# A change to a kernel

A Trainium2 kernel in raw Bass. Each change is traced through the code before it is run; then its result is given, and at the end why.

## The inputs

From the reference program:

~~~python
kernel_name = 'mk_macaron_d1_jaxref_r8_966a44'
_drawn_inputs = setup_inputs
def setup_inputs(seed: int=0):
    np.random.seed(seed)
    _w = jnp.asarray
    def _L0_attn_setup():
        import jax, jax.numpy as jnp
        import numpy as np
        HIDDEN = 256
        KEY_DIM = 256
        NUM_HEADS = 16
        EPS = 1e-05
        def rms_norm(x, w, eps=EPS):
            ms = jnp.mean(x * x, axis=-1, keepdims=True)
            return x * jax.lax.rsqrt(ms + eps) * w
        key = jax.random.key(seed)
        ks = jax.random.split(key, 6)
        bound = 1.0 / np.sqrt(HIDDEN)
        x = jax.random.normal(ks[0], (2, 256, HIDDEN), dtype=jnp.float32)
        rms_w = jnp.ones((HIDDEN,), dtype=jnp.float32)
        Wq = jax.random.uniform(ks[1], (HIDDEN, KEY_DIM), jnp.float32, -bound, bound)
        Wk = jax.random.uniform(ks[2], (HIDDEN, KEY_DIM), jnp.float32, -bound, bound)
        Wv = jax.random.uniform(ks[3], (HIDDEN, KEY_DIM), jnp.float32, -bound, bound)
        Wo = jax.random.uniform(ks[4], (KEY_DIM, HIDDEN), jnp.float32, -bound, bound)
        return {'x': x, 'rms_w': rms_w, 'Wq': Wq, 'Wk': Wk, 'Wv': Wv, 'Wo': Wo}
    _L0_attn_in = _L0_attn_setup()
    def _L0_ffn_setup():
        import jax, jax.numpy as jnp
        import numpy as np
        B, S, D, FF, E = (4, 256, 256, 1024, 2)
        key = jax.random.key(seed)
        k0, k1, k2, k3, k4 = jax.random.split(key, 5)
        s = 0.02
        return {'hidden_states': jax.random.normal(k0, (B, S, D), jnp.float32), 'gate_w': jax.random.normal(k1, (E, D), jnp.float32) * s, 'w_gate': jax.random.normal(k2, (E, FF, D), jnp.float32) * s, 'w_up': jax.random.normal(k3, (E, FF, D), jnp.float32) * s, 'w_down': jax.random.normal(k4, (E, D, FF), jnp.float32) * s}
    _L0_ffn_in = _L0_ffn_setup()
    _d = {'L0_attn_x': _L0_attn_in['x'], 'L0_attn_rms_w': _L0_attn_in['rms_w'], 'L0_attn_Wq': _L0_attn_in['Wq'], 'L0_attn_Wk': _L0_attn_in['Wk'], 'L0_attn_Wv': _L0_attn_in['Wv'], 'L0_attn_Wo': _L0_attn_in['Wo'], 'L0_ffn_gate_w': _L0_ffn_in['gate_w'], 'L0_ffn_w_gate': _L0_ffn_in['w_gate'], 'L0_ffn_w_up': _L0_ffn_in['w_up'], 'L0_ffn_w_down': _L0_ffn_in['w_down']}
    _x0 = _d['L0_attn_x']
    _d['L0_attn_x'] = jax.random.normal(jax.random.fold_in(jax.random.key(seed), 1), (8, 512, 256), dtype=_x0.dtype)
    del _x0
    return _d
def setup_inputs(seed=0):
    import zlib
    import numpy as np
    out = dict(_drawn_inputs(seed))
    spreads = {'L0_attn_rms_w': (1.0, 0.6)}
    factors = {'L0_attn_Wq': 8.0,
     'L0_attn_Wk': 8.0,
     'L0_attn_Wv': 2.836,
     'L0_attn_Wo': 2.777,
     'L0_ffn_gate_w': 5.196,
     'L0_ffn_w_gate': 3.817,
     'L0_ffn_w_up': 3.774,
     'L0_ffn_w_down': 3.773}
    for name, (base, spread) in spreads.items():
        noise = np.random.default_rng([zlib.crc32(name.encode()), seed]).standard_normal(out[name].shape)
        drawn = base * np.exp(spread * noise) if base else spread * noise
        out[name] = jnp.asarray(drawn.astype(out[name].dtype))
    for name, factor in factors.items():
        out[name] = (out[name] * factor).astype(out[name].dtype)
    return out
~~~

## The kernel

This version passes the check below. Parts that the changes do not touch are left out, as marked.

~~~python
from contextlib import ExitStack
import concourse.bass as bass
from concourse import mybir
F32 = mybir.dt.float32
F32R = mybir.dt.float32r
BF16 = mybir.dt.bfloat16
F16 = mybir.dt.float16
I32 = mybir.dt.int32
ALU = mybir.AluOpType
ACT = mybir.ActivationFunctionType
AX = mybir.AxisListType
P = 128
B, S, D = 8, 512, 256
E, FF = 2, 1024
H = 16
HD = D // H
T = S // P
KB = D // P
# ... lines 19 to 26 left out
VW = 3 * HD + 1
HALVES = 2
HH = H // HALVES
GROUPS = 4
# ... lines 31 to 50 stand in the diff
KINDS = len(S_FILLS)
FILLS = KINDS * PAIRS
PARTS = B * GROUPS
PROJ = [("q", 0), ("k", 0), ("v", 0), ("v", 1), ("q", 1), ("k", 1)]
NP = len(PROJ)
# ... lines 56 to 67 stand in the diff
REST_LAG = 1.7
QK_IN_AT = [-22, -16, -14, -14]
# ... lines 70 to 116 stand in the diff
    for b in range(B):
        first = GROUPS * b
        norm = [("stats", b, 0), ("stats", b, 1), ("rstd", b), ("norm", b), ("transpose", b, "attn", 0),
                ("transpose", b, "attn", 1)]
        for where, stage in zip(NORM_AT, norm):
# ... lines 122 to 127 left out
        for where, stage in zip(OUT_AT, out):
            put(part_at(first, where), *stage)
    for p in range(PARTS):
        put(part_at(p, QK_IN_AT[p % GROUPS]), "qk_in", p)
        for f in range(FILLS):
            put(part_at(p, f * FILL_POINTS), "scores", p, f)
            at = part_at(p, SOFTMAX_AT + (f + 0.5) * FILL_POINTS)
# ... lines 135 to 144 left out
        self.eng, self.sem, self.n = eng, sem, 0
# ... lines 146 to 149 left out
def macaron(nc, x, rms_w, gate_w, w_gate, w_up, w_down, w_attn, out):
    with ExitStack() as ctx:
        def sb(name, shape, dt):
            return ctx.enter_context(nc.sbuf_tensor(name, shape, dt))
        def bank(name):
            return ctx.enter_context(nc.psum_tensor(name, [P, S], F32))
        def sem(name):
            return ctx.enter_context(nc.semaphore(name))
        def sems(name, n):
            return [sem(f"{name}{i}") for i in range(n)]
        w16 = sb("w16", [P, E * WE], F16)
        wd16 = sb("wd16", [P, E * DE], F16)
        wa_hi = sb("wa_hi", [P, KB, 4 * D], F32R)
        wa_lo = sb("wa_lo", [P, KB, 4 * D], F32R)
        x_buf = [sb(f"x_buf{n}", [P, T, D], F32) for n in range(XBUFS)]
# ... lines 165 to 171 stand in the diff
        xt_lo = sb("xt_lo", [P, KB, S], F32R)
        hid = sb("hid", [P, 2, S], F32)
        h_hi = sb("h_hi", [P, 2, S], F16)
# ... lines 175 to 177 left out
        v_parts = [sb(f"v_parts{n}", [P, T, H, VW], BF16) for n in range(2)]
# ... lines 179 to 186 left out
        upper = sb("upper", [P, P], BF16)
        ones = sb("ones", [P, P], BF16)
# ... lines 189 to 212 left out
        l_minus_mean = sb("l_minus_mean", [P, T], F32)
        dlogit = sb("dlogit", [P, T], F32)
# ... lines 215 to 229 stand in the diff
        w_exp = sb("w_exp", [1, 2], I32)
        w_two = sb("w_two", [1, 2], I32)
        w_two16 = sb("w_two16", [1, 2], BF16)
        w_scale = sb("w_scale", [P, 2, 2], F32)
# ... lines 234 to 236 left out
        ps_s, ps_st, ps_m = bank("ps_s"), bank("ps_st"), bank("ps_m")
# ... lines 238 to 241 left out
        x_sorted = [nc.dram_tensor(f"x_sorted{n}", [PLACES, 2 * D], F16, kind="Internal").ap() for n in range(2)]
        y_sorted = [nc.dram_tensor(f"y_sorted{n}", [PLACES, D], F32, kind="Internal").ap() for n in range(2)]
        w_in = sems("w_in", PIECES)
        small_in, x_in, x_out = sem("small_in"), sems("x_in", B), sems("x_out", B)
        max_saved, max_in = sem("max_saved"), sem("max_in")
        qk_saved, qk_loaded = sems("qk_saved", HALVES), sems("qk_loaded", GROUPS)
# ... lines 248 to 256 stand in the diff
        l_dlogit, l_exp, l_prefix, l_pos = sem("l_dlogit"), sem("l_exp"), sem("l_prefix"), sem("l_pos")
        stats_done, rstd_done, res_scale_done = sem("stats_done"), sem("rstd_done"), sem("res_scale_done")
        xn_ready = sem("xn_ready")
        t_done, xt_hi_done, xt_lo_done = sem("t_done"), sem("xt_hi_done"), sem("xt_lo_done")
        g_done, u_done, tanh_done = sem("g_done"), sem("u_done"), sem("tanh_done")
        gated, h_done = sem("gated"), sem("h_done")
        h_hi_done, h_lo_done = sem("h_hi_done"), sem("h_lo_done")
        down_done, y_copied, x_updated = sem("down_done"), sem("y_copied"), sem("x_updated")
        proj_done, part1_done, rest_done, part2_done, part3_done = (
            sem("proj_done"), sem("part1_done"), sem("rest_done"), sem("part2_done"), sem("part3_done"))
# ... lines 267 to 272 left out
        def flat(ap):
            return ap.rearrange("p a b -> p (a b)")
# ... lines 275 to 278 left out
        raw, stage, split = [], [], []
# ... lines 280 to 294 left out
        for kb in range(KB):
# ... lines 296 to 300 left out
        def x_of(b):
            return x_buf[b % XBUFS]
        sets = {st[1:3]: n for n, st in enumerate([st for st in order if st[0] == "transpose" and st[3] == 0])}
        free, last = {}, None
        for st in order:
            if st[0] in ("transpose", "proj", "out_proj", "row_max", "l_prefix", "w_scale"):
                free[st] = last
                last = {"transpose": lambda b, kind, kb: (xt_lo_done, 2 * sets[b, kind] + kb + 1),
# ... lines 309 to 322 stand in the diff
            def batch_view(ap, b):
                return ap[b].rearrange("(i p) d -> p i d", p=P)
# ... lines 325 to 339 stand in the diff
                what = st[0]
                if what == "x_load":
                    b = st[1]
                    if b >= XBUFS:
                        sp.wait_ge(x_out[b - XBUFS], 16)
                    elif b >= 3:
                        sp.wait_ge(w_ready, PIECES)
# ... lines 347 to 362 stand in the diff
                    kind, g = PROJ[m]
                    c = "qk".index(kind)
                    sp.wait_ge(part3_done, NP * b + m + 1)
                    sp.dma_start(qk_scratch[2 * g + c].rearrange("r h d t -> (h d) r t"),
                                 qk_parts[:, c]).then_inc(qk_saved[g], 16)
                elif what == "qk_in":
# ... lines 369 to 371 left out
                    sp.wait_ge(qk_saved[g], 32 * (b + 1))
# ... lines 373 to 384 left out
                elif what == "row_max":
# ... lines 386 to 388 left out
                    sp.wait_ge(max_parts_done, p + 1)
                    sp.dma_start(max_scratch[g].rearrange("r i h s -> (i h) r s"), max_parts[:]).then_inc(max_saved, 16)
                    sp.wait_ge(max_saved, 16 * (p + 1))
# ... lines 392 to 395 left out
            for b in range(B):
                sp.wait_ge(x_out[b], 16)
# ... lines 398 to 422 stand in the diff
                what = st[0]
                if what == "l_rstd":
                    n = st[1]
                    pool.wait_ge(l_stats, n + 1)
# ... lines 427 to 432 left out
                    pool.tensor_tensor(l_shift[:], l_scale[:], l_minus_mean[:], ALU.mult).then_inc(l_rstd, 1)
# ... lines 434 to 436 left out
                    pool.tensor_tensor(xs[:, :, 1, :], xn_f[:], xs[:, :, 0, :], ALU.subtract).then_inc(l_lo, 1)
                elif what == "l_scatter":
# ... lines 439 to 466 stand in the diff
                    b = st[1]
                    pool.wait_ge(stats_done, b + 1)
# ... lines 469 to 473 left out
                    pool.tensor_tensor(shifts[:, 1], scales[:, 1], minus_mean[:], ALU.mult).then_inc(rstd_done, 1)
# ... lines 475 to 493 left out
                                       ALU.subtract).then_inc(lo_pool_done, 1)
        @block.scalar
# ... lines 496 to 502 stand in the diff
                    if w < GU_PIECES + DOWN_PIECES:
                        of = w // GU_PIECES
                        act.wait_ge(w_scale_done, of + 1)
                        scale = w_scale[:, of, 0:1]
                    act.activation(split[w][0], stage[w], ACT.Copy, scale=scale).then_inc(w_hi_done, 1)
                elif what == "l_norm":
                    n = st[1]
                    act.wait_ge(l_rstd, n + 1)
# ... lines 511 to 517 stand in the diff
                    ins.then_inc(l_xn, 1)
                elif what == "l_split":
                    n = st[1]
                    act.wait_ge(l_xn, n + 1)
                    if n:
                        act.wait_ge(scattered, 64 * n)
                    act.activation(xs[:, :, 0, :], xn_f[:], ACT.Copy).then_inc(l_hi, 1)
                elif what == "l_exp":
                    n = st[1]
                    act.wait_ge(l_dlogit, n + 1)
                    act.activation(e_abs[:], neg_abs[:], ACT.Exp, scale=1.0 / XSCALE).then_inc(l_exp, 1)
                elif what == "gate" and st[2] == KB - 1:
                    u = st[1]
# ... lines 531 to 536 stand in the diff
                elif what == "h_split":
                    u = st[1]
# ... lines 539 to 541 left out
                    act.activation(h_hi[:, u % 2], hid[:, u % 2, :], ACT.Copy).then_inc(h_hi_done, 1)
                elif what == "y_out":
                    g = st[1]
                    act.wait_ge(down_done, 2 * g + 2)
                    if g >= 2:
                        act.wait_ge(y_saved[g % 2], 16 * (g // 2))
# ... lines 548 to 557 stand in the diff
                    act.wait_ge(rstd_done, b + 1)
                    if b:
                        act.wait_ge(part3_done, NP * b)
                    else:
                        act.wait_ge(w_ready, GU_PIECES + DOWN_PIECES)
# ... lines 563 to 566 left out
                elif what == "transpose":
# ... lines 568 to 573 left out
                    act.activation(xt_hi[:, kb, :], ps_m[:], ACT.Copy, scale=scale).then_inc(xt_hi_done, 1)
                elif what == "proj":
                    b, m = st[1:]
                    kind, g = PROJ[m]
# ... lines 578 to 584 stand in the diff
                                       ps_m[:].rearrange("p (i h d) -> p i h d", i=2, h=H),
# ... lines 586 to 614 left out
        def _(dve):
            link = Links(dve, dve_link)
            dve.wait_ge(small_in, 32)
            dve.tensor_tensor(w_diff[:], o_buf[:, 0, :], o_buf[:, 1, :], ALU.subtract).then_inc(diff_ready, 1)
# ... lines 619 to 635 stand in the diff
                    link(dve.tensor_scalar(w_exp[:, 0:1], w_exp[:, 0:1], -1, 268, ALU.mult, ALU.add))
                    link(dve.tensor_scalar(w_exp[:, 0:1], w_exp[:, 0:1], 240, None, ALU.min))
                    link(dve.tensor_scalar(w_exp[:, 1:2], w_exp[:, 0:1], -1, 254, ALU.mult, ALU.add))
                    link(dve.tensor_scalar(w_two[:], w_exp[:], 23, None, ALU.logical_shift_left))
                    dve.tensor_copy(w_two16[:], w_two[:].bitcast(F32)).then_inc(w_two_done, 1)
# ... lines 641 to 652 left out
                    dve.wait_ge(w_scale_done, k + 1)
                elif what == "w_split":
# ... lines 655 to 660 left out
                    else:
                        ins = dve.tensor_tensor(split[w][1], stage[w], split[w][0].bitcast(F32), ALU.subtract)
# ... lines 663 to 669 stand in the diff
                        dve.wait_ge(x_in[b], 16)
                    for i in halves[part]:
                        ins = dve.bn_stats(l_bn6[:, i, :], x_of(b)[:, i, :])
                    if part:
                        link(ins)
                        if n:
                            dve.wait_ge(l_rstd, n)
                        for i in range(T):
                            ins = dve.bn_aggr(l_mean_var[:, i, :], l_bn6[:, i, :])
                        ins.then_inc(l_stats, 1)
                elif what == "l_dlogit":
# ... lines 681 to 685 left out
                    if n:
                        dve.wait_ge(l_prefix, n)
# ... lines 688 to 696 stand in the diff
                    n = st[1]
                    r = n % ROUTES
                    dve.wait_ge(l_dlogit, n + 1)
# ... lines 700 to 708 stand in the diff
                    dve.wait_ge(l_exp, n + 1)
                    link(dve.tensor_scalar(prob[:], e_abs[:], 1.0, y_scale[:], ALU.add, ALU.mult))
# ... lines 711 to 717 stand in the diff
                                                       scalar=coef[n % ROUTES][:, i:i + 1], in1=x_of(b)[:, i, :],
                                                       op0=ALU.mult, op1=ALU.add)
                    ins.then_inc(x_updated, 1)
                elif what == "up" and st[2] == KB - 1:
# ... lines 722 to 724 left out
                    dve.scalar_tensor_tensor(out=h, in0=h, scalar=1.0, in1=ps_g[:], op0=ALU.add,
                                             op1=ALU.mult).then_inc(gated, 1)
                    dve.wait_ge(gated, u + 1)
                    dve.wait_ge(u_done, u + 1)
                    dve.scalar_tensor_tensor(out=h, in0=h, scalar=H_SCALE, in1=ps_u[:], op0=ALU.mult,
                                             op1=ALU.mult).then_inc(h_done, 1)
# ... lines 731 to 737 stand in the diff
                        link(ins)
# ... lines 739 to 820 left out
                elif what == "o_norm":
# ... lines 822 to 832 left out
                    at = HD * (HG * (p % GROUPS) + 2 * r)
# ... lines 834 to 836 left out
                elif what == "out_proj":
                    b, g = st[1:]
                    dve.wait_ge(wo_done, 2 * b + g + 1)
                    dve.tensor_tensor(flat(x_of(b)[:, 2 * g:2 * g + 2, :]), ps_m[:],
                                      flat(x_of(b)[:, 2 * g:2 * g + 2, :]), ALU.add).then_inc(x_c_ready, 1)
        @block.tensor
        def _(pe):
            def three(out_ap, a, b, first, last, check=True):
                n = len(a)
                for i in range(n):
                    (a_hi, a_lo), (b_hi, b_lo) = a[i], b[i]
                    for j, (l, r) in enumerate(((a_hi, b_hi), (a_hi, b_lo), (a_lo, b_hi))):
                        ins = pe.matmul(out_ap, l, r, start=first and i == 0 and j == 0,
                                        stop=last and i == n - 1 and j == 2, skip_group_check=not check)
# ... lines 851 to 866 stand in the diff
            for st in order:
# ... lines 868 to 870 left out
                if what == "w_scale":
                    k = st[1]
                    pe.wait_ge(w_max_done, k + 1)
                    pe.transpose(ps_m[0:1, 0:P], w_max1[:, k:k + 1], ident[:]).then_inc(w_top_done, 1)
                    pe.wait_ge(w_two_done, k + 1)
                    pe.matmul(ps_m[:, 0:2], ones[0:1, :], w_two16[:], start=True, stop=True).then_inc(w_two_out, 1)
                elif what == "l_prefix":
                    n = st[1]
# ... lines 879 to 909 stand in the diff
                        pe.matmul(cols, w_hi, x_hi, start=kb == 0 and f == 0, stop=False, skip_group_check=True)
                        pe.matmul(cols, w_hi, x_lo, start=False, stop=False, skip_group_check=True)
                        ins = pe.matmul(cols, gate_up(u, kind, 1, kb, q * QF + f), x_hi, start=False,
                                        stop=kb == KB - 1, skip_group_check=True)
                    if kb == KB - 1:
# ... lines 915 to 921 stand in the diff
                        if q == 0 and u:
                            pe.wait_ge(y_copied, u // 2)
                    pe.wait_ge(h_lo_done, 2 * u + 1 + part)
                    for f in (2 * part, 2 * part + 1):
# ... lines 926 to 930 left out
                        ins = pe.matmul(ps_y[:, 0:D], lo, wd_hi, start=False, stop=q == 1 and f == QF - 1,
                                        skip_group_check=True)
                    if part:
                        ins.then_inc(down_done, 1)
                elif what == "transpose":
# ... lines 936 to 941 left out
                    src = o_buf if kind == "o" else xn
# ... lines 943 to 945 left out
                elif what == "proj":
# ... lines 947 to 959 left out
                    else:
                        at = (WQ if kind == "q" else WK) + g * P
# ... lines 962 to 964 left out
                elif what == "scores":
# ... lines 966 to 970 left out
                    for n, (hh, i, at) in enumerate(S_FILLS[f % KINDS]):
# ... lines 972 to 975 left out
                        ins = pe.matmul(ps_s[:, at + i * P:at + keys], ident16[:], mask_s[:], start=False, stop=True,
                                        skip_group_check=True)
# ... lines 978 to 982 left out
                elif what == "scores_t":
# ... lines 984 to 990 left out
                    for n, (hh, j, at) in enumerate(ST_FILLS[f % KINDS]):
# ... lines 992 to 994 left out
                        ins = pe.matmul(ps_st[:, at:at + P], ident16[:], mask_t[:], start=False, stop=True,
                                        skip_group_check=True)
# ... lines 997 to 1027 left out
def kernel(L0_attn_x, L0_attn_rms_w, L0_attn_Wq, L0_attn_Wk, L0_attn_Wv, L0_attn_Wo, L0_ffn_gate_w,
# ... lines 1029 to 1047 left out
    args = [nc.dram_tensor(n, a.shape, mybir.dt.from_np(a.dtype), kind="ExternalInput").ap()
            for n, a in arrays.items()]
    args.append(nc.dram_tensor("out", (B, S, D), F32, kind="ExternalOutput").ap())
# ... lines 1051 to 1053 left out
~~~

## The check

Each version is built for the chip and then run in the instruction-level simulator with its race detector on. The run must end, and the outputs must be finite and agree with the reference within bounds. A version can fail by a data race, a semaphore race, a deadlock, NaN or inf, wrong values, a read of memory that it has not written, or a refusal by the build. The simulator fills memory that was never written with NaN and refuses most reads of bytes that still belong to an earlier tile. The race detector takes semaphore waits and drains, with what follows from them, as order. Queue order serves between TensorE's matmuls and transposes, except in the row-tile case below; on another engine it does not order a compute instruction's write after an earlier compute instruction's read, whatever the distance. It also counts as data races, when nothing orders them, two engines on one PSUM bank and 32-partition quadrant, reads included; two matmuls from different row tiles of one tiling mode into one bank and quadrant; and two Pool instructions in which different Q7 cores both read or both write the same 16 partitions, the cores being counted from each operand's start partition. A wait on an engine's compute instruction covers its earlier compute instructions. Most reads of SBUF or PSUM bytes last written under another tensor's name are refused, padding included.

## Change 1, to the kernel above

~~~diff
--- before.py
+++ after.py
@@ -31,20 +31,26 @@
 HG = H // GROUPS
 PAIRS = HG // 2
 WQ, WK, WV, WO = 0, D, 2 * D, 3 * D
-SLOTS = T + 1
-PLACES = SLOTS * P
-UNITS = 2 * SLOTS
 QF = FB // 2
 WE = 2 * 2 * KB * FF
 DE = 2 * FB * D
 XSCALE = 2.0**11
 H_SCALE = 2.0**-54
-PASSES = [("first", 0), ("first", 1), ("first", 2), ("first", 3), ("first", 4), ("second", 0), ("second", 1),
-          ("first", 5), ("second", 2), ("first", 6), ("first", 7), ("second", 3), ("second", 4), ("second", 5),
-          ("second", 6), ("second", 7)]
-PASS_OF = {what: n for n, what in enumerate(PASSES)}
-XBUFS = 5
-ROUTES = 3
+PASSES = [[("first", 0)], [("first", 1)], [("first", 2), ("first", 3)], [("first", 4), ("first", 5)], [("second", 0)],
+          [("second", 1)], [("first", 6)], [("first", 7), ("second", 2)], [("second", 3), ("second", 4)],
+          [("second", 5)], [("second", 6)], [("second", 7)]]
+ITEMS = [(n, i, what, b) for n, batches in enumerate(PASSES) for i, (what, b) in enumerate(batches)]
+ITEM_OF = {(what, b): k for k, (n, i, what, b) in enumerate(ITEMS)}
+SLOTS = [T * len(batches) + 1 for batches in PASSES]
+ITEM_AT, SLOT_AT = [0], [0]
+for batches, slots in zip(PASSES, SLOTS):
+    ITEM_AT.append(ITEM_AT[-1] + len(batches))
+    SLOT_AT.append(SLOT_AT[-1] + slots)
+UNITS = [(n, s, q) for n, slots in enumerate(SLOTS) for s in range(slots) for q in range(2)]
+MAX_SLOTS = max(SLOTS)
+PLACES = MAX_SLOTS * P
+XBUFS = 6
+ROUTES = 4
 ONES_UNIT = 19
 S_FILLS = [[(0, 3, 0)], [(1, 3, 0)], [(0, 2, 0), (0, 0, 384)], [(1, 2, 0), (1, 0, 384)], [(0, 1, 0), (1, 1, 256)]]
 ST_FILLS = [[(0, 0, 0)], [(1, 0, 0)], [(0, 1, 0), (0, 3, 384)], [(1, 1, 0), (1, 3, 384)], [(0, 2, 0), (1, 2, 256)]]
@@ -56,12 +62,13 @@
 GU_PIECES, DOWN_PIECES = 8, 4
 PIECES = GU_PIECES + DOWN_PIECES + KB
 UNIT_POINTS = 6
-PASS_POINTS = UNIT_POINTS * UNITS
-PASS_AT = [PASS_POINTS * n for n in range(15)] + [916]
+SLOT_POINTS = 2 * UNIT_POINTS
+PASS_AT = [SLOT_POINTS * at for at in SLOT_AT[:4]] + [336, 396, 462, 522, 630, 738, 798, 865]
 PART_AT = 115
-PART_POINTS = 23
-FILL_POINTS = 2.3
-LEAD = 27
+PART_POINTS = 21
+FILL_POINTS = PART_POINTS / 10
+LEAD = 33
+PAIR_LAG = 9
 NORM_AT = [-40, -39.5, -38.5, -36, -34, -32.4]
 RESIDUAL_AT = -33
 PROJ_AT = [-30.7, -28.2, -25.7, -23.2, -20.7, -18.2]
@@ -70,47 +77,53 @@
 ROW_MAX_AT = 24
 SOFTMAX_AT = 31
 PV_LAG = 3
-OUT_AT = [130.5, 132, 134, 136]
-ROUTE_STEPS = [("l_stats", 0, 0.0), ("l_stats", 1, 0.5), ("l_rstd", 0, 1.5), ("l_norm", 0, 3.0),
-               ("l_split", 0, 4.5), ("l_dlogit", 0, 4.6), ("l_exp", 0, 6.0), ("l_prefix", 0, 6.5),
-               ("l_pos", 0, 6.6), ("l_coef", 0, 7.8), ("l_scatter", 0, 9.0), ("l_load", 0, 13.0)]
+OUT_AT = [122, 123.5, 125.5, 127.5]
+ROUTE_STEPS = [("l_stats", 0, 0.0), ("l_stats", 1, 0.5), ("l_rstd", 0, 1.5), ("l_norm", 0, 4.0),
+               ("l_split", 0, 6.0), ("l_dlogit", 0, 6.5), ("l_exp", 0, 10.5), ("l_prefix", 0, 11.0),
+               ("l_pos", 0, 11.2), ("l_coef", 0, 13.0), ("l_scatter", 0, 14.5), ("l_load", 0, 19.0)]
 START_AT = {("l_stats", 0): -60, ("l_stats", 1): -59.9, ("l_rstd", 0): -59.8, ("l_norm", 0): -59.7,
             ("l_split", 0): -59.6, ("l_dlogit", 0): -56.5, ("l_exp", 0): -56.4, ("l_prefix", 0): -55.9,
-            ("l_pos", 0): -55.8, ("l_coef", 0): -43.2, ("l_scatter", 0): -55, ("l_load", 0): -54}
-SPLIT_AT = [-50, -49, -48, -47, -46, -45.5, -45, -44.5, -43, -42, -2, 0, 14, 16]
+            ("l_pos", 0): -55.8, ("l_coef", 0): 20, ("l_scatter", 0): -55, ("l_load", 0): -54}
+MAX_AT = [-59, -58, -57, -56, -55, -54, -53, -52, -51.2, -51, -46.8, -46.6]
+SCALE_AT = [-50.5, 3.9]
+SPLIT_AT = [-50, -49, -48, -47, -46, 1.2, 2.2, 4, 5, 7, 13, 15, 26, 28]
 def part_at(p, point):
     return PART_AT + PART_POINTS * p + point
 def master():
     plan = []
     def put(at, *stage):
         plan.append((at, len(plan), stage))
-    for n, at in enumerate(PASS_AT):
-        for j in range(UNITS):
-            u, p = UNITS * n + j, at + UNIT_POINTS * j
-            if j == 1:
-                put(p, "flags", n)
-            for kb in range(KB):
-                put(p + kb, "gate", u, kb)
-                put(p + 2 + kb, "up", u, kb)
-                put(p + 10 + kb, "down", u, kb)
-            put(p + 5.5, "h_split", u)
-            if j % 2:
-                put(p + 11.3, "y_out", u // 2)
-                put(p + 12.3, "y_store", u // 2)
-        put(at + PASS_POINTS + 8, "y_gather", n)
-        put(at + PASS_POINTS + 13, "x_update", n)
-    for n, (what, b) in enumerate(PASSES):
-        at = PASS_AT[n] - LEAD
+    for u, (n, s, q) in enumerate(UNITS):
+        p = PASS_AT[n] + SLOT_POINTS * s + UNIT_POINTS * q
+        if s == 0 and q == 1:
+            put(p, "flags", n)
+        for kb in range(KB):
+            put(p + kb, "gate", u, kb)
+            put(p + 2 + kb, "up", u, kb)
+            put(p + 10 + kb, "down", u, kb)
+        put(p + 5.5, "h_split", u)
+        if q:
+            put(p + 11.3, "y_out", u // 2)
+            put(p + 12.3, "y_store", u // 2)
+    for k, (n, i, what, b) in enumerate(ITEMS):
+        end = PASS_AT[n] + SLOT_POINTS * SLOTS[n] + 5.2 * i
+        put(end + 8, "y_gather", k)
+        put(end + 13, "x_update", k)
+        at = PASS_AT[n] - LEAD - PAIR_LAG * (len(PASSES[n]) - 1 - i)
         if what == "second":
             at = max(at, part_at(GROUPS * b, OUT_AT[3] + 1))
         elif b >= 2:
             put(at - 8, "x_load", b)
         for stage, part, off in ROUTE_STEPS:
-            put((START_AT[stage, part] if n == 0 else at + off), stage, n, part)
-    for w in range(GU_PIECES + DOWN_PIECES):
-        put(-59 + w, "w_max", w)
-    put(-50.5, "w_scale", 0)
-    put(-43.5, "w_scale", 1)
+            if stage == "l_load":
+                if i == len(PASSES[n]) - 1:
+                    put(START_AT[stage, part] if n == 0 else at + off, stage, n)
+            else:
+                put(START_AT[stage, part] if n == 0 else at + off, stage, k, part)
+    for w, at in enumerate(MAX_AT):
+        put(at, "w_max", w)
+    for k, at in enumerate(SCALE_AT):
+        put(at, "w_scale", k)
     for w in range(PIECES):
         put(SPLIT_AT[w], "w_split", w)
     put(UNIT_POINTS * ONES_UNIT + 5.6, "ones")
@@ -165,7 +178,7 @@
         o_buf = sb("o_buf", [P, T, D], F32)
         xn_f = sb("xn_f", [P, T, D], F32)
         xs = sb("xs", [P, T, 2, D], F16)
-        x_t = [sb(f"x_t{n}", [P, 2 * KB, PLACES], F16) for n in range(2)]
+        x_t = [sb(f"x_t{n}", [P, 2 * KB * PLACES], F16) for n in range(2)]
         ys = [sb(f"ys{n}", [P, D], F32) for n in range(2)]
         yt = sb("yt", [P, T, D], F32)
         xt_hi = sb("xt_hi", [P, KB, S], F32R)
@@ -215,15 +228,15 @@
         neg_abs = sb("neg_abs", [P, T], F32)
         e_abs = sb("e_abs", [P, T], F32)
         prob = sb("prob", [P, T], F32)
-        sel0 = sb("sel0", [P, SLOTS], BF16)
-        from_top = sb("from_top", [P, T], F32)
+        sel0 = [sb(f"sel0{n}", [P, T + 1], BF16) for n in range(2)]
+        from_top = [sb(f"from_top{n}", [P, T], F32) for n in range(2)]
         from_top_i = sb("from_top_i", [P, T], I32)
         high_place = sb("high_place", [P, T], F32)
         place = [sb(f"place{n}", [P, T], I32) for n in range(ROUTES)]
         coef = [sb(f"coef{n}", [P, T], F32) for n in range(ROUTES)]
-        edges = sb("edges", [1, SLOTS - 2], F32)
-        strides = sb("strides", [1, SLOTS - 2], F32)
-        of_slot = [sb(f"of_slot{n}", [1, SLOTS - 2], I32) for n in range(ROUTES)]
+        edges = sb("edges", [1, MAX_SLOTS - 2], F32)
+        strides = sb("strides", [1, MAX_SLOTS - 2], F32)
+        of_slot = [sb(f"of_slot{n}", [1, MAX_SLOTS - 2], I32) for n in range(3)]
         w_max = sb("w_max", [P, GU_PIECES + DOWN_PIECES], F32)
         w_max1 = sb("w_max1", [P, 2], F32)
         w_top = sb("w_top", [1, 1], F32)
@@ -248,9 +261,9 @@
         zeroed, scattered, xt_loaded = sems("zeroed", 2), sem("scattered"), sem("xt_loaded")
         y_saved, gathered = sems("y_saved", 2), sem("gathered")
         const_ready, ones_ready, diff_ready = sem("const_ready"), sem("ones_ready"), sem("diff_ready")
-        zero_ready, v_ones_ready = sems("zero_ready", 2), sem("v_ones_ready")
-        w_max_done, w_top_done, w_two_done, w_scale_done = (
-            sem("w_max_done"), sem("w_top_done"), sem("w_two_done"), sem("w_scale_done"))
+        zero_ready, v_ones_ready = sem("zero_ready"), sem("v_ones_ready")
+        w_sum_done, w_max_done, w_top_done, w_two_done, w_scale_done = (
+            sem("w_sum_done"), sem("w_max_done"), sem("w_top_done"), sem("w_two_done"), sem("w_scale_done"))
         w_two_out = sem("w_two_out")
         w_hi_done, w_ready = sem("w_hi_done"), sem("w_ready")
         l_stats, l_rstd, l_xn, l_hi, l_lo = sem("l_stats"), sem("l_rstd"), sem("l_xn"), sem("l_hi"), sem("l_lo")
@@ -309,14 +322,16 @@
                         "proj": lambda b, m: (rest_done, NP * b + m + 1),
                         "out_proj": lambda b, g: (x_c_ready, 2 * b + g + 1),
                         "row_max": lambda p: (max_parts_done, p + 1),
-                        "l_prefix": lambda n, part: (l_pos, n + 1),
+                        "l_prefix": lambda k, part: (l_pos, k + 1),
                         "w_scale": lambda k: (w_scale_done, k + 1)}[st[0]](*st[1:])
         def lo_of(f):
             if f % KINDS == KINDS - 1:
                 return lo_pool_done, f // KINDS + 1
             return lo_done, f - f // KINDS + 1
         def y_stores(n, parity):
-            return 16 * ((SLOTS * (n + 1) + 1 - parity) // 2)
+            return 16 * ((SLOT_AT[n + 1] + 1 - parity) // 2)
+        def x_t_of(n):
+            return x_t[n % 2][:, 0:2 * KB * P * SLOTS[n]].rearrange("p (c t) -> p c t", c=2 * KB)
         block = ctx.enter_context(nc.Block())
         @block.sync
         def _(sp):
@@ -325,15 +340,14 @@
             sp.dma_start(x_of(0)[:], batch_view(x, 0)).then_inc(x_in[0], 16)
             sp.dma_start(o_buf[:, 0:E, :], gate_w.partition_broadcast(P)).then_inc(small_in, 16)
             sp.dma_start(rms_col[:], rms_w).then_inc(small_in, 16)
-            def zero(n):
-                sp.wait_ge(zero_ready[n], 1)
-                sp.dma_start(x_sorted[n].rearrange("(i p) c -> p i c", p=P),
-                             x_t[n][:].rearrange("p a b -> p (a b)").rearrange("p (i c) -> p i c", c=2 * D)
-                             ).then_inc(zeroed[n], 16)
+            def zero(n, blocks):
+                for i in blocks:
+                    sp.dma_start(x_sorted[n][i * P:(i + 1) * P, :], yt[:, 0, :].bitcast(F16)).then_inc(zeroed[n], 16)
             for w in range(PIECES):
                 sp.dma_start(stage[w], raw[w]).then_inc(w_in[w], 16)
                 if w == GU_PIECES // 2 - 1:
-                    zero(0)
+                    sp.wait_ge(zero_ready, 1)
+                    zero(0, range(SLOTS[0]))
                 elif w == GU_PIECES + DOWN_PIECES - 1:
                     sp.dma_start(x_of(1)[:], batch_view(x, 1)).then_inc(x_in[1], 16)
             for st in order:
@@ -347,16 +361,17 @@
                     sp.dma_start(x_of(b)[:], batch_view(x, b)).then_inc(x_in[b], 16)
                 elif what == "l_load":
                     n = st[1]
+                    sp.wait_ge(scattered, 64 * ITEM_AT[n + 1])
+                    if n >= 2:
+                        sp.wait_ge(u_done, 2 * SLOT_AT[n - 1])
+                    sp.dma_start_transpose(x_t_of(n), x_sorted[n % 2][0:P * SLOTS[n], :]).then_inc(xt_loaded, 16)
                     if n == 0:
-                        zero(1)
-                    sp.wait_ge(scattered, 64 * (n + 1))
-                    if n >= 2:
-                        sp.wait_ge(u_done, UNITS * (n - 1))
-                    sp.dma_start_transpose(x_t[n % 2][:], x_sorted[n % 2]).then_inc(xt_loaded, 16)
-                elif what == "x_update" and PASSES[st[1]][0] == "second":
-                    n = st[1]
-                    b = PASSES[n][1]
-                    sp.wait_ge(x_updated, n + 1)
+                        zero(1, range(MAX_SLOTS))
+                        zero(0, range(SLOTS[0], MAX_SLOTS))
+                elif what == "x_update" and ITEMS[st[1]][2] == "second":
+                    k = st[1]
+                    b = ITEMS[k][3]
+                    sp.wait_ge(x_updated, k + 1)
                     sp.dma_start(batch_view(out, b), x_of(b)[:]).then_inc(x_out[b], 16)
                 elif what == "proj_rest" and PROJ[st[2]][0] != "v":
                     b, m = st[1:]
@@ -398,25 +413,28 @@
         @block.gpsimd
         def _(pool):
             link = Links(pool, pool_link)
-            pool.memset(x_t[0][:], 0.0).then_inc(zero_ready[0], 1)
+            pool.memset(yt[:, 0, :], 0.0).then_inc(zero_ready, 1)
             link(pool.memset(ident[:], 0.0))
             link(pool.affine_select(out=ident[:], in_=ident[:], compare_op=ALU.not_equal, fill=1.0,
                                     base=0, pattern=[[-1, P]], channel_multiplier=1))
             link(pool.memset(ones[:], 1.0))
             link(pool.affine_select(out=upper[:], in_=ones[:], compare_op=ALU.is_ge, fill=0.0,
                                     base=-1, pattern=[[1, P]], channel_multiplier=-1))
-            link(pool.iota(from_top_i[:], pattern=[[-P, T]], base=PLACES - 1, channel_multiplier=-1))
-            pool.tensor_copy(from_top[:], from_top_i[:])
+            for n in range(2):
+                link(pool.iota(from_top_i[:], pattern=[[-P, T]], base=P * (T * (n + 1) + 1) - 1, channel_multiplier=-1))
+                link(pool.tensor_copy(from_top[n][:], from_top_i[:]))
             link(pool.tensor_copy(ident16[:], ident[:]))
             link(pool.memset(mask_s[:], 0.0))
             link(pool.affine_select(out=mask_t[:], in_=mask_s[:], compare_op=ALU.is_ge,
                                     fill=HUGE, base=0, pattern=[[1, P]], channel_multiplier=-1))
             link(pool.affine_select(out=mask_s[:], in_=mask_s[:], compare_op=ALU.is_ge,
                                     fill=HUGE, base=0, pattern=[[-1, P]], channel_multiplier=1))
-            for s in range(1, SLOTS - 1):
+            for s in range(1, MAX_SLOTS - 1):
                 pool.memset(edges[:, s - 1:s], float(P * s))
             pool.memset(strides[:], float(WE))
-            pool.memset(sel0[:], 0.0)
+            for n in range(2):
+                pool.memset(sel0[n][:], 0.0)
+                pool.memset(v_parts[n][:, :, :, 3 * HD:], 1.0).then_inc(v_ones_ready, 1)
             pool.memset(minus_half[:], -0.5).then_inc(const_ready, 1)
             pool.wait_ge(const_ready, 1)
             for st in order:
@@ -439,28 +457,30 @@
                     n = st[1]
                     pool.wait_ge(l_pos, n + 1)
                     pool.wait_ge(l_lo, n + 1)
-                    if n < 2:
-                        pool.wait_ge(zeroed[n], 16)
-                    else:
-                        pool.wait_ge(xt_loaded, 16 * (n - 1))
+                    p = ITEMS[n][0]
+                    if p < 2:
+                        pool.wait_ge(zeroed[p], 16 * SLOTS[p])
+                    else:
+                        if p < 4:
+                            pool.wait_ge(zeroed[p % 2], 16 * MAX_SLOTS)
+                        pool.wait_ge(xt_loaded, 16 * (p - 1))
                     for i in range(T):
                         pool.indirect_dma_start(
-                            x_sorted[n % 2], bass.IndirectOffsetOnAxis(ap=place[n % ROUTES][:, i:i + 1], axis=0),
+                            x_sorted[p % 2], bass.IndirectOffsetOnAxis(ap=place[n % ROUTES][:, i:i + 1], axis=0),
                             xs[:, i].rearrange("p a d -> p (a d)"), None).then_inc(scattered, 16)
-                    if n == 0:
-                        pool.memset(x_t[1][:], 0.0).then_inc(zero_ready[1], 1)
-                        link(pool.memset(v_parts[0][:], 1.0))
-                        pool.memset(v_parts[1][:], 1.0).then_inc(v_ones_ready, 1)
-                        pool.wait_ge(v_ones_ready, 1)
                 elif what == "y_gather":
                     n = st[1]
+                    p = ITEMS[n][0]
                     for parity in range(2):
-                        pool.wait_ge(y_saved[parity], y_stores(n, parity))
+                        pool.wait_ge(y_saved[parity], y_stores(p, parity))
                     if n:
                         pool.wait_ge(x_updated, n)
+                    else:
+                        for parity in range(2):
+                            pool.wait_ge(zeroed[parity], 16 * MAX_SLOTS)
                     for i in range(T):
                         pool.indirect_dma_start(
-                            yt[:, i, :], None, y_sorted[n % 2],
+                            yt[:, i, :], None, y_sorted[p % 2],
                             bass.IndirectOffsetOnAxis(ap=place[n % ROUTES][:, i:i + 1], axis=0)
                         ).then_inc(gathered, 16)
                 elif what == "rstd":
@@ -496,7 +516,14 @@
         def _(act):
             for st in order:
                 what = st[0]
-                if what == "w_split":
+                if what == "w_max" and st[1] >= GU_PIECES:
+                    w = st[1]
+                    act.wait_ge(w_in[w], 16)
+                    if w > GU_PIECES:
+                        act.wait_ge(w_sum_done, w - GU_PIECES)
+                    act.activation(flat(hid[:]), stage[w], ACT.Abs,
+                                   accum_out=w_max[:, w:w + 1]).then_inc(w_sum_done, 1)
+                elif what == "w_split":
                     w = st[1]
                     act.wait_ge(w_in[w], 16)
                     scale = 1.0
@@ -511,7 +538,7 @@
                     if n:
                         act.wait_ge(l_lo, n)
                         act.wait_ge(l_dlogit, n)
-                    src = x_of(PASSES[n][1])
+                    src = x_of(ITEMS[n][3])
                     for i in range(T):
                         ins = act.activation(xn_f[:, i, :], src[:, i, :], ACT.Identity,
                                              bias=l_shift[:, i:i + 1], scale=l_scale[:, i:i + 1])
@@ -531,6 +558,7 @@
                     act.wait_ge(g_done, u + 1)
                     if u == 0:
                         act.wait_ge(w_scale_done, 1)
+                        act.wait_ge(w_sum_done, DOWN_PIECES)
                     if u >= 2:
                         act.wait_ge(h_lo_done, 2 * u - 2)
                     act.activation(hid[:, u % 2, :], ps_g[:], ACT.Tanh, scale=g_scale[:]).then_inc(tanh_done, 1)
@@ -548,10 +576,10 @@
                     act.activation(ys[g % 2][:], ps_y[:, 0:D], ACT.Copy).then_inc(y_copied, 1)
                 elif what == "y_store":
                     g = st[1]
-                    n, s = g // SLOTS, g % SLOTS
+                    n, s, _ = UNITS[2 * g]
                     act.wait_ge(y_copied, g + 1)
                     if s == 0 and n >= 2:
-                        act.wait_ge(gathered, 64 * (n - 1))
+                        act.wait_ge(gathered, 64 * ITEM_AT[n - 1])
                     act.dma_start(y_sorted[n % 2][s * P:(s + 1) * P, :], ys[g % 2][:]).then_inc(y_saved[g % 2], 16)
                 elif what == "norm":
                     b = st[1]
@@ -578,7 +606,7 @@
                     act.wait_ge(proj_done, NP * b + m + 1)
                     if kind == "v":
                         if b == 0:
-                            act.wait_ge(v_ones_ready, 1)
+                            act.wait_ge(v_ones_ready, 2)
                         if b >= 2:
                             act.wait_ge(pv_done, GROUPS * FILLS * (b - 1))
                         act.activation(v_parts[b % 2][:, 2 * g:2 * g + 2, :, 0:HD],
@@ -619,17 +647,18 @@
             dve.wait_ge(diff_ready, 1)
             for st in order:
                 what = st[0]
-                if what == "w_max":
+                if what == "w_max" and st[1] < GU_PIECES:
                     w = st[1]
                     dve.wait_ge(w_in[w], 16)
                     ins = dve.tensor_reduce(w_max[:, w:w + 1], stage[w], AX.X, ALU.max, apply_absolute_value=True)
-                    for k, (at, end) in enumerate(((0, GU_PIECES), (GU_PIECES, GU_PIECES + DOWN_PIECES))):
-                        if w == end - 1:
-                            link(ins)
-                            dve.tensor_reduce(w_max1[:, k:k + 1], w_max[:, at:end], AX.X,
-                                              ALU.max).then_inc(w_max_done, 1)
+                    if w == GU_PIECES - 1:
+                        link(ins)
+                        dve.tensor_reduce(w_max1[:, 0:1], w_max[:, 0:GU_PIECES], AX.X, ALU.max).then_inc(w_max_done, 1)
                 elif what == "w_scale":
                     k = st[1]
+                    if k:
+                        dve.wait_ge(w_sum_done, DOWN_PIECES)
+                        dve.tensor_reduce(w_max1[:, 1:2], w_max[:, GU_PIECES:], AX.X, ALU.max).then_inc(w_max_done, 1)
                     dve.wait_ge(w_top_done, k + 1)
                     link(dve.tensor_reduce(w_top[:], ps_m[0:1, 0:P], AX.X, ALU.max))
                     link(dve.tensor_scalar(w_exp[:, 0:1], w_top[:].bitcast(I32), 23, None, ALU.logical_shift_right))
@@ -663,7 +692,7 @@
                     ins.then_inc(w_ready, 1)
                 elif what == "l_stats":
                     n, part = st[1:]
-                    kind, b = PASSES[n]
+                    kind, b = ITEMS[n][2:]
                     if kind == "second":
                         dve.wait_ge(x_c_ready, 2 * b + 1 + part)
                     elif part == 0:
@@ -688,9 +717,10 @@
                         dve.wait_ge(l_exp, n)
                     if n == 0:
                         dve.wait_ge(const_ready, 1)
-                    dve.tensor_scalar(sel0[:, 0:T], dlogit[:], 0.0, None, ALU.is_ge)
-                    dve.scalar_tensor_tensor(out=high_place[:], in0=dlogit[:], scalar=0.0, in1=from_top[:],
-                                             op0=ALU.is_lt, op1=ALU.mult)
+                    p, i = ITEMS[n][0:2]
+                    dve.tensor_scalar(sel0[i][:, 0:T], dlogit[:], 0.0, None, ALU.is_ge)
+                    dve.scalar_tensor_tensor(out=high_place[:], in0=dlogit[:], scalar=0.0,
+                                             in1=from_top[len(PASSES[p]) - 1 - i][:], op0=ALU.is_lt, op1=ALU.mult)
                     dve.scalar_tensor_tensor(out=neg_abs[:], in0=dlogit[:], scalar=-1.0, in1=dlogit[:],
                                              op0=ALU.mult, op1=ALU.min).then_inc(l_dlogit, 1)
                 elif what == "l_pos":
@@ -700,9 +730,14 @@
                     dve.wait_ge(l_prefix, n + 1)
                     if n >= ROUTES:
                         dve.wait_ge(gathered, 64 * (n - ROUTES + 1))
-                    dve.tensor_tensor(place[r][:], high_place[:], ps_m[:, 0:T], ALU.add)
-                    dve.scalar_tensor_tensor(out=of_slot[r][:], in0=edges[:], scalar=ps_m[0:1, T:T + 1],
-                                             in1=strides[:], op0=ALU.is_ge, op1=ALU.mult).then_inc(l_pos, 1)
+                    p, i = ITEMS[n][0:2]
+                    ins = dve.tensor_tensor(place[r][:], high_place[:], ps_m[:, 0:T], ALU.add)
+                    if i == len(PASSES[p]) - 1:
+                        between = slice(0, SLOTS[p] - 2)
+                        ins = dve.scalar_tensor_tensor(out=of_slot[p % 3][:, between], in0=edges[:, between],
+                                                       scalar=ps_m[0:1, T:T + 1], in1=strides[:, between],
+                                                       op0=ALU.is_ge, op1=ALU.mult)
+                    ins.then_inc(l_pos, 1)
                 elif what == "l_coef":
                     n = st[1]
                     r = n % ROUTES
@@ -711,7 +746,7 @@
                     link(dve.reciprocal(coef[r][:], prob[:]))
                 elif what == "x_update":
                     n = st[1]
-                    b = PASSES[n][1]
+                    b = ITEMS[n][3]
                     dve.wait_ge(gathered, 64 * (n + 1))
                     for i in range(T):
                         ins = dve.scalar_tensor_tensor(out=x_of(b)[:, i, :], in0=yt[:, i, :],
@@ -731,7 +766,7 @@
                 elif what == "stats":
                     b, part = st[1:]
                     if part == 0:
-                        dve.wait_ge(x_updated, PASS_OF["first", b] + 1)
+                        dve.wait_ge(x_updated, ITEM_OF["first", b] + 1)
                     for i in halves[part]:
                         ins = dve.bn_stats(bn6[:, i, :], x_of(b)[:, i, :])
                     if part:
@@ -851,16 +886,16 @@
                 return ins
             expert = {}
             def gate_up(u, kind, part, kb, f):
-                n, s = u // UNITS, u % UNITS // 2
+                n, s, _ = UNITS[u]
                 at = w_at(kind, part, kb, f * P)
-                if s in (0, SLOTS - 1):
+                if s in (0, SLOTS[n] - 1):
                     at += WE * (s > 0)
                     return w16[:, at:at + P]
                 return w16[:, bass.ds(expert[n, s] + at, P)]
             def down(u, part, f):
-                n, s = u // UNITS, u % UNITS // 2
+                n, s, _ = UNITS[u]
                 at = wd_at(part, f)
-                if s in (0, SLOTS - 1):
+                if s in (0, SLOTS[n] - 1):
                     at += DE * (s > 0)
                     return wd16[:, at:at + D]
                 return wd16[:, bass.ds(expert[n, s] // 2 + at, D)]
@@ -879,31 +914,36 @@
                     pe.wait_ge(l_dlogit, n + 1)
                     if n == 0:
                         pe.wait_ge(const_ready, 1)
-                    pe.matmul(ps_m[:, 0:SLOTS], upper[:], sel0[:], start=True, stop=False, skip_group_check=True)
-                    for i in range(T):
-                        ins = pe.matmul(ps_m[:, i + 1:SLOTS], ones[:], sel0[:, 0:T - i], start=False,
-                                        stop=i == T - 1, skip_group_check=True)
+                    i = ITEMS[n][1]
+                    places = ps_m[:, 0:T + 1]
+                    pe.matmul(places, upper[:], sel0[i][:], start=True, stop=False, skip_group_check=True)
+                    for m in range(T * i):
+                        pe.matmul(places, ones[:], sel0[0][:, m:m + 1].to_broadcast([P, T + 1]), start=False, stop=False,
+                                  skip_group_check=True)
+                    for m in range(T):
+                        ins = pe.matmul(ps_m[:, m + 1:T + 1], ones[:], sel0[i][:, 0:T - m], start=False,
+                                        stop=m == T - 1, skip_group_check=True)
                     ins.then_inc(l_prefix, 1)
                 elif what == "flags":
                     n = st[1]
-                    for s in range(1, SLOTS - 1):
-                        expert[n, s] = pe.value_load(of_slot[n % ROUTES][0:1, s - 1:s], min_val=0, max_val=WE)
+                    for s in range(1, SLOTS[n] - 1):
+                        expert[n, s] = pe.value_load(of_slot[n % 3][0:1, s - 1:s], min_val=0, max_val=WE)
                 elif what in ("gate", "up"):
                     u, kb = st[1:]
-                    n, s, q = u // UNITS, u % UNITS // 2, u % 2
+                    n, s, q = UNITS[u]
                     kind, ps = (0, ps_g) if what == "gate" else (1, ps_u)
                     if kb == 0:
                         if u == 0:
                             pe.wait_ge(w_ready, KB * (kind + 1))
                         elif u == 2:
                             pe.wait_ge(w_ready, GU_PIECES)
-                        if u % UNITS == 0 and what == "gate":
+                        if s == 0 and q == 0 and what == "gate":
                             pe.wait_ge(xt_loaded, 16 * (n + 1))
-                            pe.wait_ge(l_pos, n + 1)
+                            pe.wait_ge(l_pos, ITEM_AT[n + 1])
                         if u:
                             pe.wait_ge(gated if what == "gate" else h_done, u)
                     tokens = slice(s * P, (s + 1) * P)
-                    x_hi, x_lo = x_t[n % 2][:, kb, tokens], x_t[n % 2][:, KB + kb, tokens]
+                    x_hi, x_lo = x_t_of(n)[:, kb, tokens], x_t_of(n)[:, KB + kb, tokens]
                     for f in range(QF):
                         cols = ps[:, f * P:(f + 1) * P]
                         w_hi = gate_up(u, kind, 0, kb, q * QF + f)
@@ -915,7 +955,7 @@
                         ins.then_inc(g_done if what == "gate" else u_done, 1)
                 elif what == "down":
                     u, part = st[1:]
-                    n, s, q = u // UNITS, u % UNITS // 2, u % 2
+                    n, s, q = UNITS[u]
                     if part == 0:
                         if u < 3:
                             pe.wait_ge(w_ready, GU_PIECES + (1, 2, DOWN_PIECES)[u])
~~~

### Trace

1. Hunks in order.
   - Constants: `PASSES` becomes 12 lists, with `ITEMS` (16), `SLOTS`, `ITEM_AT`, `SLOT_AT`, `MAX_SLOTS`, `XBUFS = 6` and `ROUTES = 4`.
   - Plan times: `PASS_AT`, `LEAD`, `PAIR_LAG`, `MAX_AT`, `SCALE_AT`, `SPLIT_AT`, `START_AT`.
   - Buffers: `x_t` flat with `PLACES = 1152`; `sel0` and `from_top` doubled; `of_slot` by pass modulo 3.
   - Semaphores: a single `zero_ready`, the new `w_sum_done`, and `y_stores` by `SLOT_AT`.
   - SP: zeroing in 128-row blocks from `yt`; `l_load` per pass.
   - Pool: constants, `v_parts` ones, scatter waits, gather waits.
   - ACT: down pieces' sizes by `ACT.Abs` with `accum_out`, staged in `hid`.
   - DVE: `w_max`, `w_scale`, `l_dlogit`, `l_pos`, `x_update`.
   - PE: prefix matmuls with a broadcast operand, flags, unit indices.

2. Counts. `SLOTS` is 5,5,9,9,5,5,5,9,9,5,5,5. `SLOT_AT` is 0,5,10,19,28,33,38,43,52,61,66,71,76. `PASS_AT` starts 0,60,120,228,336. Route starts per item after 0 are 27,78,87,186,195,303,363,429,480,489,588,597,705,765,832, so items stay in order. Every `second` start exceeds its `part_at` bound; the last is 832 against 831.5.

3. Do places of a pair collide? For i = 0, `from_top[1]` is 1151 - t. For i = 1, `from_top[0]` is 639 - t, which equals 1151 - 512 - t. The low count of item 0 is added through the `T * i` = 4 broadcast matmuls on `sel0[0]`. All 1024 places are distinct, and padding lies in the middle. `sel0[0]` is rewritten only after the wait on `l_prefix`, n. The arithmetic is right.

4. Are `place` and `coef` reused too early with four slots? Item 4's `l_pos` waits `gathered` 64, and gather 0 stands at 68 against 197. `l_coef` 4 at 199 follows `x_update` 0 at 73. `l_coef` 15 at 845 follows `x_update` 11 at 751. The DVE read and the later write are tied through `l_dlogit` to `l_exp`, on which `l_coef` waits. `of_slot[p % 3]` is rewritten for pass 3 near 206, after flags 0 at 6, with `l_prefix` carrying PE order. Closed.

5. Does the sum in place of a maximum hurt? `flat(hid)` holds 1024 values, so the scaled sum is near 2^14 to 2^15 and the mean element near 16 to 32. fp16 hi plus lo still resolves that well, and no element can exceed the sum. `hid` is guarded by `w_sum_done`, 4 before the first Tanh. `w_scale` 1 waits the same count before its reduce. `y_scale` comes at 3.9, and `l_coef` 0 at 20. Values hold.

6. Is `yt` safe as the zero source? Pool's memset raises `zero_ready` and SP waits for 1. `yt[:, 0, :]` as F16 is [128, 512], matching a row block of `2 * D`. Gather 0 waits `16 * MAX_SLOTS` = 144 on both `zeroed` semaphores, which is the full total on each. The source is held until all zeroing ends.

7. Pass 0's scatter: SP issues `zero(0, range(5))`, giving 80, and Pool waits `zeroed[0]` for `16 * SLOTS[0]` = 80. The four further blocks come in the `l_load` 0 branch after `sp.wait_ge(scattered, 64 * ITEM_AT[1])`, which the scatter itself must meet. No later increment can reach the semaphore before that wait passes. This count is exact.

8. Pass 1's scatter: SP runs `zero(1, range(MAX_SLOTS))`. That is nine DMAs, each `.then_inc(zeroed[n], 16)`, back to back with no wait between them. Their total on `zeroed[1]` is 144. Pool runs `if p < 2: pool.wait_ge(zeroed[p], 16 * SLOTS[p])`, which is 80. Which increments make up the 80? The Trainium skill's DMA page states that each DMA's engines finish independently and that completion is not FIFO per issuing engine. Two DMAs in flight on one semaphore can therefore fill each other's count. Blocks 5 to 8 can contribute while a block among 0 to 4 is still unfinished.

9. Could another wait have already settled all nine? Item 1's scatter also waits `l_pos` 2 and `l_lo` 2. Those lead back to `x_in[1]`, whose load SP issued before the nine DMAs, and to ACT, DVE and PE work. Act's `scattered` 64 is item 0's scatter. No printed wait for 144 precedes it: gather 0 stands at 68 and scatter 1 at 27 + 14.5 = 41.5. The printed chain offers nothing that orders blocks 5 to 8. The time gap is long, but time is not order to the detector. The consequence on data is that the scatter's rows of `x_sorted[1]` can be unordered with the zero writes.

10. Remaining places. Scatter for p = 2 and 3 waits 144 on `zeroed[p % 2]` and then `xt_loaded` 16 or 32, which is exact. `xt_loaded` has one transpose per pass. `l_load` 2 waits `u_done` 2·`SLOT_AT[1]` = 10, the ten units of pass 0. `y_store` for pass 2 waits `gathered` 64·`ITEM_AT[1]` = 64. Batch 6's load waits `x_out[0]`, whose update stands at 409, before 421. `v_ones_ready` receives 2 and is awaited at 2. Growth in SBUF is about 8 KiB for `x_t` and 4 KiB for the sixth `x_buf`; the total cannot be formed from the printed lines.

11. Weighing. Schedule, place arithmetic and slot reuse hold. The partial wait of 80 on a semaphore with nine unordered DMAs totalling 144 is present on every schedule. The likeliest report is on that ambiguous wait, a semaphore race. The alternative label is a data race on `x_sorted[1]` between zeroing and scatter, since it rests on the same wait. A refusal over space is less likely.

Verdict before the run: it fails with a semaphore race (chance of passing: 17 in 100).

### Result

The version failed with a semaphore race.

~~~text
SemaphoreRace: Pool (I-968) waits for semaphore $140 zeroed1 >= 80, which can be met by SP (I-78) (incremented it to 16), SP (I-79) (incremented it to 32), SP (I-80) (incremented it to 48), SP (I-81) (incremented it to 64), SP (I-82) (incremented it to 80) and also by SP (I-82) (incremented it to 80), SP (I-83) (incremented it to 96), SP (I-84) (incremented it to 112), SP (I-85) (incremented it to 128), SP (I-86) (incremented it to 144): on hardware the wait may pass after either.
~~~

## Trying a fix

Step 8 found this fault: `zeroed1 >= 80` can be met by I-78 to I-82 or with help from I-83 to I-86, reaching 144. The repair makes pass 1 await all nine stores; pass 0's 80 remains exact, as step 7 counted.

~~~diff
--- before.py
+++ after.py
@@ -460,5 +460,5 @@
                     p = ITEMS[n][0]
                     if p < 2:
-                        pool.wait_ge(zeroed[p], 16 * SLOTS[p])
+                        pool.wait_ge(zeroed[p], 16 * (MAX_SLOTS if p else SLOTS[0]))
                     else:
                         if p < 4:
~~~

Pass 1 now awaits 144, the full total on `zeroed[1]`, so no uncounted increment remains. No deadlock arises: SP issues those nine stores after `scattered` 64, which item 0 supplies alone. Later waits of 144 agree. What remains is a fault hidden so far, such as staging that shares bytes with `yt` or `hid` in left-out lines, an SBUF ordering gap, or accuracy from the summed weight scale. Chance of passing: 77 in 100.

The patched version passed the check.

The pass confirms the fault and cures it: pass 1's scatter awaits the full total, and the hidden faults that the forecast feared did not show. It does not reach a chip, where the patched version was not run. Given up is the overlap of that scatter with the zeroing of blocks 5 to 8 of `x_sorted[1]`. A second semaphore for those blocks, in `zero` and in the later waits, would be another way to mend it.

## Why change 1 failed

The rule is in the Trainium skill's DMA page: the engines of a DMA finish independently, DMAs of one issuer need not complete in order, and an intermediate count does not tell which bytes have landed. Before the change, `zero(n)` issued one DMA per buffer, and its 16 was the whole total.

A chip can be harmed: a late zero block may overwrite scattered rows of `x_sorted[1]`. The gap in the plan between the zeroing and the scatter is not order. The failing version was not run on a chip.

The trace in hindsight. The forecast was right, and by the real cause. Step 8 decided it, and step 9 supported it by finding no printed wait that settles all nine stores before pass 1's scatter. Step 7 rightly cleared the like wait of pass 0, which the patched version keeps. The space doubt of steps 10 and 11 rested on left-out lines; the patched version keeps those buffers and passes, which settles it. The second label in step 11, a data race on `x_sorted[1]`, hangs on the same wait, and the patched version closes that wait.

To carry over. When one DMA is split into several that share a semaphore, compare each wait with the total of all increments that may be in flight by then. A wait for the first few is sound if the later increments are ordered after that wait, as pass 0's are, or after all the increments that it counts, as they would be if SP waited for those before it issued the rest.
